# Two graph neural layers, the second integrated over twelve Euler steps

A Trainium2 kernel in raw Bass, and a series of changes to it. Each change is traced through the code, then its result is given.

The kernel turns the edge list into an adjacency matrix `adj` with one-hot matmuls, and a fallback block rebuilds it when a flag reports an overflow. A first layer aggregates neighbours, multiplies by `w0t`, adds the residual, normalises the rows and produces a starting `state`. The second layer runs `STEPS` = 12 steps over 7 chunks of 3 or 4 tiles: the tensor engine aggregates a chunk into one of two PSUM banks, the vector engine scales it into `agg` and splits it into two fp16 halves, and two projections with `gelu` between them feed a `tanh` and the state update. The tensor, scalar, vector and sync engines each run their own program, and within a block only counted semaphores such as `t_agg`, `t_alo`, `t_hid`, `t_gelu`, `t_hlo`, `t_out`, `t_pre` and `t_tanh` order them. The tensor engine issues the projections of one chunk in the middle of the aggregation of a later chunk, so the order of calls on each queue decides whether all the waits can be met.

## The inputs

The reference program's inputs, by name, type and shape:

~~~text
x: float32 [3125, 128]
src: int32 [50000]
dst: int32 [50000]
L0_gnn_W: float32 [128, 128]
L0_gnn_b: float32 [128]
L1_gnn_W_in: float32 [128, 128]
L1_gnn_b_in: float32 [128]
L1_gnn_W1: float32 [128, 256]
L1_gnn_b1: float32 [256]
L1_gnn_W2: float32 [256, 128]
L1_gnn_b2: float32 [128]
L1_gnn_clearance: float32 [1]
~~~

## The kernel

This version passes the check below. Parts that the changes do not touch are left out, as marked.

~~~python
from contextlib import ExitStack
import concourse.bass as bass
from concourse import mybir
ALU = mybir.AluOpType
ACT = mybir.ActivationFunctionType
AX = mybir.AxisListType
F32 = mybir.dt.float32
F16 = mybir.dt.float16
I32 = mybir.dt.int32
P = 128
STEPS = 12
DT = 6.0 / STEPS
EPS = 1e-5
LN_SCALE = 2.0 ** 11
J = 7
CH = 512
GROUPS = 26
STEPS_1 = 8
STEPS_2 = GROUPS // 2
CLASSES = 32
TILES = (4, 3, 4, 3, 4, 3, 4)
ds = bass.ds
def wait(eng, sem, value):
    if not (isinstance(value, int) and value <= 0):
        eng.wait_ge(sem, value)
# ... lines 26 to 32 left out
def graph_layers_kernel(nc, x, src, dst, W0, b0, W_in, b_in, W1, b1, W2, b2, clearance, out):
    N, D = x.shape
    E = src.shape[0]
    HID = W1.shape[1]
    KT = sum(TILES)
    EC = 2 * STEPS_1 * GROUPS
    WJ = 448
    NP = J * WJ
    WC = NP // CLASSES
    NCH = len(TILES)
    PW = KT * 2 * D
    K0 = [sum(TILES[:c]) for c in range(NCH)]
    assert E <= P * EC and D == P and WC <= P and CLASSES * WC == NP and N <= NP and HID == 2 * D and NP <= KT * P and KT * P - NP < P
    rdeg_dram = nc.dram_tensor("rdeg_scratch", [NP], F32, kind="Internal").ap()
    w_max_dram = nc.dram_tensor("w_max_scratch", [P * 3], F32, kind="Internal").ap()
    x_dram = nc.dram_tensor("x_scratch", [P, KT * D], F32, kind="Internal").ap()
    x1_dram = nc.dram_tensor("x1_scratch", [P, KT * D], F32, kind="Internal").ap()
# ... lines 50 to 57 left out
    PIECES = [list(pieces(c)) for c in range(NCH)]
    def piece_rows(dram, piece):
        row, n, _, _ = piece
        return dram[ds(row, n, CLASSES), :]
    def piece_tile(tiles, piece):
        _, n, p, tile = piece
        return tiles[p:p + n, tile, :]
    with ExitStack() as ctx:
        def sb(name, shape, dt=F32):
            return ctx.enter_context(nc.sbuf_tensor(name, shape, dt))
        def sem(name):
            return ctx.enter_context(nc.semaphore(name))
# ... lines 70 to 93 left out
        psum = ctx.enter_context(nc.psum_tensor("psum", [P, 8, CH], F32))
# ... lines 95 to 103 left out
        def pairs(v, n):
            return v.rearrange("p (u n t) -> p u n t", n=n, t=2)
# ... lines 106 to 155 left out
        def iota_over(n_pairs, n):
            return pairs(iota2, P)[:, 0:1, 0:n, :].broadcast_to([P, n_pairs, n, 2])
        def over_places(v, n):
            u = v.shape[1] // 2
            return v.rearrange("p (u o t) -> p u o t", o=1, t=2).broadcast_to([P, u, n, 2])
        def edge_rows(dram, tile):
            full = E // EC
            yield dram[0:full * EC].rearrange("(p c) -> p c", c=EC), tile[0:full, :]
# ... lines 164 to 181 left out
        N_XLOADS = sum(len(p) for p in PIECES)
        N_WLOADS = 9
        N_EDGES = 4
        PAD_SRC = -CLASSES * P * (KT + 1)
# ... lines 186 to 193 left out
        FLAGB = 4
        DEG = ps[J][:, 0:WJ]
        BANK_CLASSES = (5, 5, 5, 5, 4, 4, 4)
# ... lines 197 to 201 left out
        with nc.Block() as block:
            @block.sync
            def _(sp):
                sp.wait_ge(s_fill, 2)
                for dram, tile in ((src, src_i), (dst, dst_i)):
                    for part, rows_of_part in edge_rows(dram, tile):
                        sp.dma_start(rows_of_part, part).then_inc(s_edges, 16)
                sp.dma_start(w0_f32, W0).then_inc(s_w, 16)
                sp.dma_start(w_in, W_in).then_inc(s_w, 16)
                sp.dma_start(w1_f32, W1).then_inc(s_w, 16)
                sp.dma_start(w2_f32, W2.rearrange("(h p) n -> p h n", p=P)).then_inc(s_w, 16)
                for row, dram in ((b0_row, b0), (b2_row, b2), (b_in_row, b_in)):
                    sp.dma_start(row, dram.rearrange("(a n) -> a n", a=1).broadcast_to([P, D])).then_inc(s_w, 16)
                with nc.allow_non_contiguous_dma("bias columns"):
                    sp.dma_start(b1_col[:, :], b1.rearrange("(h p) -> p h", p=P)).then_inc(s_w, 16)
                    sp.dma_start(decay[:, 0:1], clearance.rearrange("(a n) -> a n", a=1).broadcast_to([P, 1])).then_inc(s_w, 16)
                sp.wait_ge(s_fill, 3)
                for c in range(0, NCH, 2):
                    for piece in PIECES[c]:
                        sp.dma_start(piece_tile(x_all, piece), piece_rows(x, piece)).then_inc(s_xall, 16)
                sp.wait_ge(s_xall, 16 * N_XLOADS)
                sp.dma_start(x_dram[:, :], parts[:, 0:PW].bitcast(F32)).then_inc(s_xkept, 16)
                sp.wait_ge(s_wm, 7)
                with nc.allow_non_contiguous_dma("three words a partition"):
                    sp.dma_start(w_max_dram.rearrange("(p c) -> p c", c=3), w_max[:, 6:9]).then_inc(s_wmout, 16)
                sp.wait_ge(s_wmout, 16)
                sp.dma_start(w_max_all, w_max_dram.rearrange("(a n) -> a n", a=1).broadcast_to([P, 3 * P]))\
                    .then_inc(s_wmall, 16)
            @block.gpsimd
            def _(pool):
                pool.memset(src_i, PAD_SRC).then_inc(s_fill, 1)
                pool.memset(dst_i, 0).then_inc(s_fill, 1)
                pool.memset(parts[:, 0:PW].bitcast(F32), 0.0).then_inc(s_fill, 1)
                pool.memset(one_column, 0.0).then_inc(s_fill, 1)
                pool.iota(pairs(iota2, P)[:, 0, :, :], [[1, P], [0, 2]], base=0, channel_multiplier=0,
                          allow_small_or_imprecise_dtypes=True).then_inc(s_iota, 1)
                pool.memset(ident[:, :], 0.0).then_inc(s_id, 1)
                pool.memset(tri, 1.0).then_inc(s_id, 1)
                pool.wait_ge(s_id, 2)
                pool.affine_select(out=ident[:, :], in_=ident[:, :], compare_op=ALU.not_equal, fill=1.0, base=0,
                                   pattern=[[-1, P]], channel_multiplier=1).then_inc(s_const, 1)
                pool.affine_select(out=tri, in_=tri, compare_op=ALU.is_ge, fill=0.0, base=-1,
                                   pattern=[[1, P]], channel_multiplier=-1).then_inc(s_tri, 1)
                pool.wait_ge(s_fill, 4)
                pool.memset(one_column[:, P:P + 1], 1.0).then_inc(s_zero, 1)
                pool.memset(zeros, 0.0).then_inc(s_zero, 1)
                pool.memset(all_ones, 1.0).then_inc(s_zero, 1)
            @block.scalar
            def _(act):
# ... lines 251 to 254 left out
                def copy_base(banks, cut, n, v, s_base, s_basec):
                    for chain in range(2):
                        for half in range(2):
                            act.wait_ge(s_base, 2 * chain + half + 1)
                            lo, hi = cut[half] * 2 * n, cut[half + 1] * 2 * n
                            nc.scalar.activation(v[:, chain * cut[2] * 2 * n + lo:chain * cut[2] * 2 * n + hi],
                                                 ps[banks[chain][half]][:, 0:hi - lo], ACT.Copy).then_inc(s_basec, 1)
                def copy_rank(table, g, u, rank, s_rank, s_rankc):
                    b, lo, hi = table[g]
                    act.wait_ge(s_rank, g + 1)
                    nc.scalar.activation(rank[:, lo * u:hi * u], ps[b][:, 0:(hi - lo) * u], ACT.Copy).then_inc(s_rankc, 1)
                copy_base(BASE1, PAIR1, KT, v1[0], p_base, p_basec)
                for g in range(len(RANK1)):
                    copy_rank(RANK1, g, U1, rank1, p_rank, p_rankc)
                act.wait_ge(s_xall, 16 * N_XLOADS)
                for k in range(KT):
                    wait(act, s_lnsum, k - 3)
                    nc.scalar.activation(ln_squares[:, k % 4, :], x_all[:, k, :], ACT.Copy,
                                         accum_out=ln_sum[:, k:k + 1]).then_inc(s_lnsum, 1)
# ... lines 274 to 276 left out
                for k in range(KT):
                    wait(act, s_lnsq, k - 3)
                    nc.scalar.activation(ln_squares[:, k % 4, :], x_all[:, k, :], ACT.Square,
                                         bias=ln_neg_mean[:, k:k + 1], accum_out=ln_sq[:, k:k + 1]).then_inc(s_lnsq, 1)
# ... lines 281 to 284 left out
                for g, (b, lo, hi) in enumerate(TAB1):
                    act.wait_ge(p_used, STEPS_1 * USES1)
                    act.wait_ge(q_key, 1)
                    wait(act, p_tabb, g)
                    nc.scalar.activation(
                        key_a.rearrange("p (g k) -> p g k", g=GROUPS)[:, lo:hi, 0:KT],
# ... lines 291 to 315 left out
            def _(dve):
                link = Chain(dve, s_cd)
                dve.wait_ge(s_edges, 16 * N_EDGES)
                dve.wait_ge(s_const, 1)
                nc.vector.tensor_copy(ident_f16[:, :], ident[:, :]).then_inc(s_id, 1)
                RE = 1.5 * 2.0 ** 23
                link(nc.vector.tensor_scalar(s_class, src_i, CLASSES - 1, None, ALU.bitwise_and))
# ... lines 323 to 343 left out
                def own_counts(oh, steps, n, v, s_basec, s_v, s_prod):
# ... lines 345 to 347 left out
                    def own(i):
                        wait(dve, s_v, min(i + 1, steps - 1))
                        nc.vector.tensor_tensor(here(i), here(i), v[i % 4], ALU.mult).then_inc(s_prod, 1)
                    for i in range(steps - 1):
                        wait(dve, s_v, i)
                        wait(dve, s_prod, i - 2)
                        nc.vector.tensor_tensor(v[(i + 1) % 4], v[i % 4], here(i), ALU.add).then_inc(s_v, 1)
                        if i >= 1:
# ... lines 356 to 358 left out
                def row_one_hots(i, rank, u, ring, s_row, s_used, uses):
                    wait(dve, s_used, (i - len(ring) + 1) * uses)
                    nc.vector.tensor_tensor(pairs(ring[i % len(ring)], P), over_places(rank[:, i * u:(i + 1) * u], P),
                                            iota_over(u // 2, P), ALU.is_equal).then_inc(s_row, 1)
                dve.wait_ge(p_oh, STEPS_1)
                values(tile_oh, tile_val, C1, KT, (a16, b16), p_val)
                dve.wait_ge(s_w0t, 1)
                nc.vector.tensor_copy(w0t, ps[7][:, 0:D]).then_inc(s_w0t, 1)
                small = Chain(dve, s_wm)
                dve.wait_ge(s_w, 16 * N_WLOADS)
                for i, w in enumerate((w1_f32, b1_col[:, :], w2_flat)):
                    small(nc.vector.tensor_reduce(w_max[:, i:i + 1], w, AX.X, ALU.max))
# ... lines 371 to 432 left out
                dve.wait_ge(s_flag, 3)
                nc.vector.tensor_scalar(flag_f16, flag, P - 0.5, None, ALU.is_gt).then_inc(s_flag, 1)
                dve.wait_ge(s_wmall, 16)
                small(nc.vector.tensor_reduce(w_max[:, 0:3], w_max_all.rearrange("p (q c) -> p c q", c=3), AX.X, ALU.max))
# ... lines 437 to 450 left out
                dve.wait_ge(s_flagsum, 1)
                nc.vector.tensor_copy(overflow[:, :], ps[FLAGB][:, 0:1]).then_inc(s_flagc, 1)
                dve.wait_ge(s_hi0, 1)
                nc.vector.tensor_tensor(ln_parts[:, :, 1, :], x_all, ln_parts[:, :, 0, :], ALU.subtract).then_inc(s_lo0, 1)
                dve.wait_ge(s_lo0, 1)
                dve.wait_ge(q_tabc, 2 * len(TAB2))
                for k in range(KT):
                    wait(dve, s_mused, (k - 1) * J)
                    row = slice(k * CLASSES, (k + 1) * CLASSES)
                    nc.vector.tensor_tensor(pairs(src_oh[k % 2], P), over_places(tab_low[:, row], P),
                                            iota_over(CLASSES // 2, P), ALU.is_equal).then_inc(s_soh, 1)
                    nc.vector.tensor_tensor(pairs(mid_oh[k % 2], WC), over_places(tab_mid[:, row], WC),
                                            iota_over(CLASSES // 2, WC), ALU.is_equal).then_inc(s_moh, 1)
            @block.tensor
            def _(pe):
                pe.wait_ge(s_tri, 1)
                pe.wait_ge(s_zero, 3)
                pe.wait_ge(s_id, 3)
                def counts(oh, steps, n, banks, cut, s_oh, s_base):
                    for chain in range(2):
                        for half in range(2):
                            lo, hi = cut[half] * 2 * n, cut[half + 1] * 2 * n
                            out_bank = ps[banks[chain][half]][:, 0:hi - lo]
                            for i in range(steps):
                                if chain == 0 and half == 0:
                                    pe.wait_ge(s_oh, i + 1)
                                for ch in range(2):
                                    at = (2 * i + ch) * cut[2] * 2 * n
                                    last = nc.tensor.matmul(out_bank, tri, oh[:, at + lo:at + hi],
                                                            start=(i == 0 and ch == 0),
                                                            stop=(chain == 0 and i == steps - 1 and ch == 1))
# ... lines 482 to 487 left out
                def ranks(oh, table, g, u, n, s_prod, s_rank):
                    b, lo, hi = table[g]
                    pe.wait_ge(s_prod, hi)
                    for place in range(n):
                        last = nc.tensor.matmul(ps[b][:, 0:(hi - lo) * u], eye,
                                                pairs(oh[:, lo * u * n:hi * u * n], n)[:, :, place, :],
                                                start=(place == 0), stop=(place == n - 1))
                    last.then_inc(s_rank, 1)
                def clear(table, n, before):
                    for g, (b, lo, hi) in enumerate(table):
                        before(b)
                        nc.tensor.matmul(ps[b][:, 0:(hi - lo) * n], eye, zeros[:, 0:(hi - lo) * n], start=True, stop=True)
                def place_rows(i, chain, item, u, at, ring, val, n, columns, table, s_used):
                    pair, t = u // 2, u % 2
                    b, o = bank_at(table, item)
                    v = val.rearrange("p (v u n t) -> p v u n t", v=2, n=n, t=2)[:, :, at // 2, :, t]
                    nc.tensor.matmul(ps[b][:, o * 2 * n:(o + 1) * 2 * n].rearrange("p (v n) -> p v n", v=2),
                                     pairs(ring[i % len(ring)], P)[:, pair, :, t], v, start=False, stop=True,
                                     skip_group_check=True).then_inc(s_used, 1)
                counts(tile_oh, STEPS_1, KT, BASE1, PAIR1, p_oh, p_base)
                pe.wait_ge(s_w, N_WLOADS * 16)
                nc.tensor.transpose(ps[7][:, 0:D], w0_f32, ident[:, :]).then_inc(s_w0t, 1)
                for g in range(len(RANK1)):
                    ranks(tile_oh, RANK1, g, U1, KT, p_prod, p_rank)
                def bank_read_1(b):
                    if b == 7:
                        pe.wait_ge(s_w0t, 2)
                    if b == 0:
                        pe.wait_ge(p_basec, 1)
                clear(TAB1, 2 * KT, bank_read_1)
                pe.wait_ge(p_val, 4)
                for i in range(STEPS_1):
                    pe.wait_ge(p_row, i + 1)
                    for u in range(U1):
                        place_rows(i, u // GROUPS, u % GROUPS, u, i * U1 + u, row_oh1, tile_val, KT, C1, TAB1, p_used)
                counts(class_oh, STEPS_2, CLASSES, BASE2, PAIR2, q_oh, q_base)
                pe.wait_ge(p_taba, len(TAB1))
                pe.wait_ge(p_tabb, len(TAB1))
                for g in range(len(RANK2)):
                    ranks(class_oh, RANK2, g, U2, CLASSES, q_prod, q_rank)
                clear(TAB2, 2 * CLASSES, lambda b: pe.wait_ge(q_basec, b) if b else None)
                pe.wait_ge(q_val, 4)
                for i in range(STEPS_2):
                    pe.wait_ge(q_row, i + 1)
                    for u in range(U2):
                        if u % (KT + 1) < KT:
                            place_rows(i, u // (KT + 1), u % (KT + 1), u, i * U2 + u, row_oh2, class_val, CLASSES, C2,
                                       TAB2, q_used)
                pe.wait_ge(s_flag, 4)
                pe.wait_ge(q_basec, 4)
                nc.tensor.matmul(ps[FLAGB][:, 0:1], all_ones, flag_f16, start=True, stop=True).then_inc(s_flagsum, 1)
                def degrees(k, j):
                    nc.tensor.matmul(DEG, sum_in_row[j], adj_block(k, j), start=False, stop=(k == KT - 1 and j == J - 1))
                pe.wait_ge(q_rankc, len(RANK2))
                nc.tensor.matmul(DEG, eye, zeros[:, 0:WJ], start=True, stop=False)
                pe.wait_ge(s_flagc, 1)
                for k in range(KT):
                    pe.wait_ge(s_soh, k + 1)
                    pe.wait_ge(s_moh, k + 1)
                    for j in range(J):
                        wait(pe, s_bankfree, (k - 1) * J + j + 1)
                        for i in range(CLASS0[j], CLASS0[j + 1]):
                            at = (i - CLASS0[j]) * WC
# ... lines 551 to 570 left out
        with nc.Block() as block:
            @block.sync
            def _(sp):
                with overflowed(sp):
                    sp.wait_ge(g_fill, 2)
                    for dram, tile in ((src, src_g), (dst, dst_g)):
                        for part, rows_of_part in edge_rows(dram, tile):
                            sp.dma_start(rows_of_part, part).then_inc(g_edges, 16)
            @block.gpsimd
            def _(pool):
                with overflowed(pool):
                    pool.memset(src_g, PAD_SRC).then_inc(g_fill, 1)
                    pool.memset(dst_g, 0).then_inc(g_fill, 1)
                    pool.memset(one_column_g, 0.0).then_inc(g_ones, 1)
                    pool.wait_ge(g_ones, 1)
                    pool.memset(one_column_g[:, P:P + 1], 1.0).then_inc(g_ones, 1)
                    pool.iota(iota_dst, [[1, NP]], base=-(NP // 2), channel_multiplier=0,
                              allow_small_or_imprecise_dtypes=True).then_inc(g_iota, 1)
                    pool.iota(iota_g, [[1, P]], base=0, channel_multiplier=0,
                              allow_small_or_imprecise_dtypes=True).then_inc(g_iota, 1)
            @block.vector
            def _(dve):
                with overflowed(dve):
                    link = Chain(dve, g_edge_f)
                    dve.wait_ge(g_edges, 64)
                    dve.wait_ge(g_iota, 2)
                    for whole, pos in ((src_g, src_f), (dst_g, dst_f)):
                        link(nc.vector.tensor_scalar(class_g, whole, CLASSES - 1, None, ALU.bitwise_and))
                        link(nc.vector.scalar_tensor_tensor(pos, class_g, float(CLASSES * WC - 1), whole,
                                                            ALU.mult, ALU.add))
                        link(nc.vector.tensor_scalar(pos, pos, 1.0 / CLASSES, None, ALU.mult))
                    link(nc.vector.tensor_scalar(dst_f, dst_f, float(-(NP // 2)), None, ALU.add))
                    dve.sem_inc(s_evac, 1)
                    with dve.Fori(0, KT) as k:
                        with dve.Fori(0, EC) as c:
                            n = k * EC + c
                            dve.wait_ge(s_ohused, n + 1)
                            nc.vector.tensor_scalar(onehot_dst[:, ds((n % 2) * NP, NP)], iota_dst,
                                                    dst_f[:, ds(c, 1)], None, ALU.is_equal)
                            nc.vector.tensor_scalar(onehot_src[:, ds((n % 2) * P, P)], iota_g, src_f[:, ds(c, 1)],
                                                    None, ALU.is_equal).then_inc(s_oh, 1)
                        dve.wait_ge(s_oh, (k + 1) * EC)
                        nc.vector.tensor_scalar(src_f, src_f, float(-P), None, ALU.add).then_inc(s_rel, 1)
                        dve.wait_ge(s_rel, k + 1)
                        dve.wait_ge(s_ohused, 2 + (k + 1) * EC)
                        for i in range(J):
                            last = nc.vector.tensor_copy(adj[:, ds(k * NP + WJ * i, WJ)], ps[i][:, 0:WJ])
                        last.then_inc(s_evac, 1)
            @block.tensor
            def _(pe):
                with overflowed(pe):
                    pe.sem_inc(s_ohused, 2)
                    def products(k, c, start, stop):
                        n = k * EC + c
                        pe.wait_ge(s_oh, n + 1)
                        for i in range(J):
                            last = nc.tensor.matmul(ps[i][:, 0:WJ], onehot_src[:, ds((n % 2) * P, P)],
                                                    onehot_dst[:, ds((n % 2) * NP + WJ * i, WJ)], start=start, stop=stop)
                        last.then_inc(s_ohused, 1)
                        return last
                    with pe.Fori(0, KT) as k:
                        pe.wait_ge(s_evac, k + 1)
                        products(k, 0, True, False)
                        with pe.Fori(1, EC - 1) as c:
                            products(k, c, False, False)
                        products(k, EC - 1, False, True)
                    pe.wait_ge(s_evac, KT + 1)
                    pe.wait_ge(g_ones, 2)
                    nc.tensor.matmul(DEG, one_column_g[:, 0:P], adj[:, 0:WJ], start=True, stop=False)
                    with pe.Fori(0, KT) as k:
                        for j in range(J):
                            nc.tensor.matmul(DEG, one_column_g[:, P - j:2 * P - j], adj[:, ds(k * NP + j * WJ, WJ)],
                                             start=False, stop=False)
                    nc.tensor.matmul(DEG, one_column_g[:, 0:P], adj[:, 0:WJ], start=False, stop=True)
        LAST = STEPS - 1
# ... lines 646 to 653 left out
        def cols(c):
            return slice(K0[c] * P, min((K0[c] + TILES[c]) * P, NP))
        def width(c):
            return min(TILES[c] * P, NP - K0[c] * P)
        def nodes(c):
            return TILES[c] * D
# ... lines 660 to 668 left out
        HALVES = ((0, 0), (1, 0), (0, 1))
# ... lines 670 to 680 left out
        Y, LNT, INB = ps[6], ps[7], ps[5]
        HIDB, OUTB = (ps[2], ps[3]), ps[4]
        def bank_of(n):
            return ps[n % 2]
        with nc.Block() as block:
            @block.sync
            def _(sp):
                for c in range(NCH):
                    wait(sp, u_add, c)
                    sp.dma_start(x_buf[:, 0:nodes(c)], tiles_of(x_dram, c)).then_inc(u_xin, 16)
                    if c == 0:
                        sp.wait_ge(s_rdeg, 1)
                        sp.dma_start(rdeg_dram.rearrange("(j m) -> j m", j=J), rdeg_rows).then_inc(s_rdegout, 16)
                        sp.wait_ge(s_rdegout, 16)
                        sp.dma_start(rdeg[:, :], rdeg_dram.rearrange("(a n) -> a n", a=1).broadcast_to([P, NP]))\
                            .then_inc(s_rdegall, 16)
                    sp.wait_ge(u_x1, c + 1)
                    sp.dma_start(tiles_of(x1_dram, c), x1_buf[:, 0:nodes(c)]).then_inc(u_x1out, 16)
                sp.wait_ge(u_x1out, 16 * NCH)
                sp.wait_ge(t_agg, LAST * NCH)
                sp.dma_start(x1_all, x1_dram[:, :]).then_inc(t_x1, 16)
                n = 0
                for c in range(NCH):
                    sp.wait_ge(t_fin, c + 1)
                    for piece in PIECES[c]:
                        sp.dma_start(piece_rows(out, piece), piece_tile(x1_all.rearrange("p (k d) -> p k d", k=KT), piece))\
                            .then_inc(t_store, 16)
                        n += 1
                sp.wait_ge(t_store, 16 * n)
            @block.tensor
            def _(pe):
                def aggregate(n, t, c, before=None, after=None):
                    for k in range(KT):
                        if before is not None:
                            before(k)
                        for h in range(2):
                            at = (t % 2) * PW + (2 * k + h) * D
                            last = nc.tensor.matmul(bank_of(n)[:, 0:width(c)], parts[:, at:at + D],
                                                    adj[:, k * NP + cols(c).start:k * NP + cols(c).stop],
                                                    start=(k == 0 and h == 0), stop=(k == KT - 1 and h == 1))
                        if after is not None:
                            after(k)
                    return last
                def product(c):
                    pe.wait_ge(u_sum, c + 1)
                    wait(pe, u_x1, c)
                    for i in range(TILES[c]):
                        last = nc.tensor.matmul(Y[:, i * D:(i + 1) * D], agg[:, i * P:(i + 1) * P], w0t,
                                                start=True, stop=True)
                    last.then_inc(u_y, 1)
                def normed_to_features(c):
                    pe.wait_ge(u_ln, c + 1)
                    wait(pe, u_lntc, c)
                    for i in range(TILES[c]):
                        last = nc.tensor.transpose(LNT[:, i * P:(i + 1) * P], normed[:, i * D:(i + 1) * D], ident[:, :])
                    last.then_inc(u_lnt, 1)
                def input_product(c):
                    pe.wait_ge(u_lntc, c + 1)
                    wait(pe, u_pre, c)
                    for i in range(TILES[c]):
                        last = nc.tensor.matmul(INB[:, i * D:(i + 1) * D], lnt_buf[:, i * P:(i + 1) * P], w_in,
                                                start=True, stop=True)
                    last.then_inc(u_in, 1)
                for c in range(NCH):
                    def after(k, c=c):
                        if c >= 1 and k == 2:
                            product(c - 1)
                        if c >= 2 and k == 4:
                            normed_to_features(c - 2)
                        if c >= 2 and k == 10:
                            input_product(c - 2)
                    wait(pe, u_sum, c - 1)
                    aggregate(c, 1, c, after=after).then_inc(u_agg, 1)
                def project_up(n, c):
                    pe.wait_ge(t_alo, n + 1)
                    wait(pe, t_gelu, 2 * n)
                    for half in range(2):
                        for i, (hw, ha) in enumerate(HALVES):
                            last = nc.tensor.matmul(HIDB[half][:, 0:width(c)], w1_half[hw][:, half * P:(half + 1) * P],
                                                    agg_half[ha][:, 0:width(c)], start=(i == 0), stop=(i == 2))
                        last.then_inc(t_hid, 1)
                def project_down(n, c):
                    wait(pe, t_pre, n)
                    pe.wait_ge(t_hlo, 2 * n + 2)
                    for a in range(TILES[c]):
                        for half in range(2):
                            for i, (hw, ha) in enumerate(HALVES):
                                last = nc.tensor.matmul(OUTB[:, a * D:(a + 1) * D], hid_half[half][ha][:, a * P:(a + 1) * P],
                                                        w2_half[hw][:, half, :], start=(half == 0 and i == 0),
                                                        stop=(half == 1 and i == 2))
                    last.then_inc(t_out, 1)
                UP = 5
                def down_at(c):
                    return 13 if c == 0 else 16 if c == NCH - 1 else 19
                for t in range(STEPS):
                    for c in range(NCH):
                        n = t * NCH + c
                        def before(k, t=t, c=c):
                            if c == 0 and k in K0:
                                if t == 0:
                                    pe.wait_ge(u_lo, K0.index(k) + 1)
                                else:
                                    pe.wait_ge(t_parts, (t - 1) * NCH + K0.index(k) + 1)
                        def after(k, n=n, c=c):
                            if n == 0:
                                if k == 2:
                                    product(NCH - 1)
                                if k == 4:
                                    normed_to_features(NCH - 2)
                                if k == 10:
                                    input_product(NCH - 2)
                                if k == K0[NCH - 1] - 1:
                                    normed_to_features(NCH - 1)
                                    input_product(NCH - 1)
                            else:
                                if k == UP:
                                    project_up(n - 1, (c - 1) % NCH)
                                if k == down_at(c):
                                    project_down(n - 1, (c - 1) % NCH)
                        if n < 2:
                            pe.wait_ge(u_sum, NCH - 1 + n)
                        else:
                            pe.wait_ge(t_aggs, n - 1)
                        aggregate(NCH + n, t, c, before, after).then_inc(t_agg, 1)
                project_up(STEPS * NCH - 1, NCH - 1)
                project_down(STEPS * NCH - 1, NCH - 1)
            @block.scalar
            def _(act):
                def features(c):
                    act.wait_ge(u_lnt, c + 1)
                    wait(act, u_in, c)
                    nc.scalar.activation(lnt_buf[:, 0:nodes(c)], LNT[:, 0:nodes(c)], ACT.Copy).then_inc(u_lntc, 1)
                def variance(c):
                    act.wait_ge(u_mean, c + 1)
                    for i in range(TILES[c]):
                        ins = nc.scalar.activation(squares[:, i * D:(i + 1) * D], x1_buf[:, i * D:(i + 1) * D], ACT.Square,
                                                   bias=stat[:, 1, i:i + 1], accum_out=stat[:, 2, i:i + 1])
                    ins.then_inc(u_sq, 1)
                    act.wait_ge(u_sq, c + 1)
                    nc.scalar.activation(stat[:, 3, 0:TILES[c]], stat[:, 2, 0:TILES[c]], ACT.Copy, scale=1.0 / D,
                                         bias=EPS).then_inc(u_var, 1)
                    act.wait_ge(u_var, c + 1)
                    nc.scalar.activation(stat[:, 4, 0:TILES[c]], stat[:, 3, 0:TILES[c]], ACT.Sqrt).then_inc(u_root, 1)
                def normalize(c):
                    act.wait_ge(u_inv, c + 1)
                    wait(act, u_lnt, c)
                    for i in range(TILES[c]):
                        ins = nc.scalar.activation(normed[:, i * D:(i + 1) * D], x1_buf[:, i * D:(i + 1) * D], ACT.Relu,
                                                   scale=stat[:, 5, i:i + 1], bias=stat[:, 6, i:i + 1])
                    ins.then_inc(u_ln, 1)
                def first_state(c):
                    act.wait_ge(u_pre, c + 1)
                    nc.scalar.activation(tiles_of(state, c), pre_buf[:, 0:nodes(c)], ACT.Tanh).then_inc(u_st, 1)
                for c in range(NCH):
                    if c >= 1:
                        features(c - 1)
                    variance(c)
                    if c >= 1:
                        first_state(c - 1)
                    normalize(c)
                features(NCH - 1)
                first_state(NCH - 1)
                def gelu(t, c):
                    n = t * NCH + c
                    for half in range(2):
                        act.wait_ge(t_hid, 2 * n + 1 + half)
                        wait(act, t_hlo, 2 * n - 1 + half)
                        nc.scalar.activation(hid[half][:, 0:width(c)], HIDB[half][:, 0:width(c)], ACT.Gelu,
                                             bias=b1_col[:, half:half + 1], scale=gelu_scale[:, t:t + 1]).then_inc(t_gelu, 1)
                def tanh(t, c):
                    act.wait_ge(t_pre, t * NCH + c + 1)
                    nc.scalar.activation(diff[:, 0:nodes(c)], diff[:, 0:nodes(c)], ACT.Tanh).then_inc(t_tanh, 1)
                for t in range(STEPS):
                    gelu(t, 0)
                    for c in range(1, NCH - 1):
                        tanh(t, c - 1)
                        gelu(t, c)
                    tanh(t, NCH - 2)
                    gelu(t, NCH - 1)
                    tanh(t, NCH - 1)
            @block.vector
            def _(dve):
                def residual(c):
                    n = nodes(c)
                    dve.wait_ge(u_agg, c + 1)
                    wait(dve, u_y, c)
                    nc.vector.tensor_scalar(agg[:, 0:width(c)], bank_of(c)[:, 0:width(c)], 1.0 / LN_SCALE, None, ALU.mult)\
                        .then_inc(u_sum, 1)
                    dve.wait_ge(u_y, c + 1)
                    dve.wait_ge(u_xin, 16 * (c + 1))
                    wait(dve, u_x1out, 16 * c)
                    wait(dve, u_ln, c)
                    nc.vector.tensor_tensor(x1_buf[:, 0:n], Y[:, 0:n], x_buf[:, 0:n], ALU.add).then_inc(u_add, 1)
                    dve.wait_ge(u_add, c + 1)
# ... lines 875 to 880 left out
                def add_bias(c):
                    dve.wait_ge(u_in, c + 1)
                    wait(dve, u_st, c)
                    nc.vector.tensor_tensor(by_tile(pre_buf[:, 0:nodes(c)], c), by_tile(INB[:, 0:nodes(c)], c),
                                            row_over(b_in_row, c), ALU.add).then_inc(u_pre, 1)
# ... lines 886 to 894 left out
                def first_halves(c):
                    dve.wait_ge(u_st, c + 1)
                    s = by_tile(tiles_of(state, c), c)
                    nc.vector.tensor_scalar(half_tiles(0, c, 0), s, scale[:, 0:1], None, ALU.mult).then_inc(u_hi, 1)
                    dve.wait_ge(u_hi, c + 1)
                    nc.vector.scalar_tensor_tensor(half_tiles(0, c, 1), s, scale[:, 0:1], half_tiles(0, c, 0),
                                                   ALU.mult, ALU.subtract).then_inc(u_lo, 1)
                link = Chain(dve, u_cf)
                nc.vector.tensor_scalar(rdeg_rows, DEG[0:J, :], 1.0, None, ALU.max).then_inc(s_degmax, 1)
                dve.wait_ge(s_degmax, 1)
                nc.vector.reciprocal(rdeg_rows, rdeg_rows).then_inc(s_rdeg, 1)
                for c in range(NCH):
                    residual(c)
                    if c >= 1:
                        add_bias(c - 1)
                    inverse_root(c)
                    if c >= 1:
                        first_halves(c - 1)
                add_bias(NCH - 1)
                first_halves(NCH - 1)
                def mean(t, c):
                    n = t * NCH + c
                    w = width(c)
                    dve.wait_ge(t_agg, n + 1)
                    nc.vector.tensor_tensor(agg[:, 0:w], bank_of(NCH + n)[:, 0:w], rdeg[:, cols(c)], ALU.mult)\
                        .then_inc(t_aggs, 1)
                    dve.wait_ge(t_aggs, n + 1)
                    wait(dve, t_hid, 2 * n)
                    nc.vector.tensor_copy(agg_half[0][:, 0:w], agg[:, 0:w]).then_inc(t_ahi, 1)
                    dve.wait_ge(t_ahi, n + 1)
                    nc.vector.tensor_tensor(agg_half[1][:, 0:w], agg[:, 0:w], agg_half[0][:, 0:w], ALU.subtract)\
                        .then_inc(t_alo, 1)
                def split_hidden(t, c):
                    n = t * NCH + c
                    w = width(c)
                    wait(dve, t_out, n)
                    for half in range(2):
                        hi, lo = hid_half[half]
                        dve.wait_ge(t_gelu, 2 * n + 1 + half)
                        nc.vector.tensor_scalar(hi[:, 0:w], hid[half][:, 0:w], mlp_scale[:, 1:2], None, ALU.mult)\
                            .then_inc(t_hhi, 1)
                        dve.wait_ge(t_hhi, 2 * n + 1 + half)
                        nc.vector.scalar_tensor_tensor(lo[:, 0:w], hid[half][:, 0:w], mlp_scale[:, 1:2], hi[:, 0:w],
                                                       ALU.mult, ALU.subtract).then_inc(t_hlo, 1)
                def before_tanh(t, c):
                    dve.wait_ge(t_out, t * NCH + c + 1)
                    nc.vector.scalar_tensor_tensor(by_tile(diff[:, 0:nodes(c)], c), by_tile(OUTB[:, 0:nodes(c)], c),
                                                   out_unscale[:, :], row_over(b2_row, c), ALU.mult, ALU.add).then_inc(t_pre, 1)
                def update(t, c):
                    n = t * NCH + c
                    s, d = tiles_of(state, c), diff[:, 0:nodes(c)]
                    dve.wait_ge(t_tanh, n + 1)
                    nc.vector.scalar_tensor_tensor(d, s, decay[:, 1:2], d, ALU.mult, ALU.add).then_inc(t_cs, 1)
                    dve.wait_ge(t_cs, n + 1)
                    nc.vector.scalar_tensor_tensor(s, d, DT, s, ALU.mult, ALU.add).then_inc(t_state, 1)
                    dve.wait_ge(t_state, n + 1)
                    if t == LAST:
                        dve.wait_ge(t_x1, 16)
                        nc.vector.tensor_tensor(tiles_of(x1_all, c), tiles_of(x1_all, c), s, ALU.add).then_inc(t_fin, 1)
                        return
                    hi, lo = half_tiles(t + 1, c, 0), half_tiles(t + 1, c, 1)
                    nc.vector.tensor_scalar(hi, by_tile(s, c), scale[:, t + 1:t + 2], None, ALU.mult).then_inc(t_shi, 1)
                    dve.wait_ge(t_shi, n + 1)
                    nc.vector.scalar_tensor_tensor(lo, by_tile(s, c), scale[:, t + 1:t + 2], hi, ALU.mult, ALU.subtract)\
                        .then_inc(t_parts, 1)
                dve.wait_ge(s_rdegall, 16)
                dve.wait_ge(u_x1out, 16 * NCH)
                for t in range(STEPS):
                    mean(t, 0)
                    split_hidden(t, 0)
                    for c in range(1, NCH - 1):
                        mean(t, c)
                        before_tanh(t, c - 1)
                        update(t, c - 1)
                        split_hidden(t, c)
                    before_tanh(t, NCH - 2)
                    update(t, NCH - 2)
                    mean(t, NCH - 1)
                    split_hidden(t, NCH - 1)
                    before_tanh(t, NCH - 1)
                    update(t, NCH - 1)
_INS = ['x', 'src', 'dst', 'L0_gnn_W', 'L0_gnn_b', 'L1_gnn_W_in', 'L1_gnn_b_in', 'L1_gnn_W1', 'L1_gnn_b1', 'L1_gnn_W2',
        'L1_gnn_b2', 'L1_gnn_clearance']
def kernel(**inputs):
# ... lines 979 to 984 left out
    for name in _INS:
        a = _np.ascontiguousarray(inputs[name])
        arrays[f"in_{name}"] = a
        args.append(nc.dram_tensor(f"in_{name}", a.shape, _mybir.dt.from_np(a.dtype), kind="ExternalInput").ap())
    shape = inputs['x'].shape
    args.append(nc.dram_tensor("out_0", shape, _mybir.dt.float32, kind="ExternalOutput").ap())
# ... lines 991 to 994 left out
~~~

## The check

Each version is built for the chip and then run in the instruction-level simulator with its race detector on. The run must end, and the outputs must be finite and agree with the reference within bounds. A version can fail by a data race (a PSUM bank conflict among them), a semaphore race, a deadlock, NaN or inf, wrong values, a read of memory that it has not written, or a refusal by the build. The simulator fills memory that was never written with NaN and refuses most reads of bytes that still belong to an earlier tile.

## Change 1, to the kernel above

This one passes the check and is taken as given; some later changes start from it.

~~~diff
--- before.py
+++ after.py
@@ -709,8 +709,8 @@
                 sp.wait_ge(t_store, 16 * n)
             @block.tensor
             def _(pe):
-                def aggregate(n, t, c, before=None, after=None):
-                    for k in range(KT):
+                def aggregate(n, t, c, before=None, after=None, tiles=range(KT)):
+                    for k in tiles:
                         if before is not None:
                             before(k)
                         for h in range(2):
~~~

## Change 2, to the kernel above

~~~diff
--- before.py
+++ after.py
@@ -852,7 +852,9 @@
                     nc.scalar.activation(diff[:, 0:nodes(c)], diff[:, 0:nodes(c)], ACT.Tanh).then_inc(t_tanh, 1)
                 for t in range(STEPS):
                     gelu(t, 0)
-                    for c in range(1, NCH - 1):
+                    gelu(t, 1)
+                    tanh(t, 0)
+                    for c in range(2, NCH - 1):
                         tanh(t, c - 1)
                         gelu(t, c)
                     tanh(t, NCH - 2)
~~~

The change makes the scalar engine issue `gelu(t, 1)` before `tanh(t, 0)` in every step and leaves the other engines' orders as they were. Two things are to be checked: whether the `t_hid` and `t_hlo` counts that `gelu(t, 1)` waits for can be reached without `t_tanh` from `tanh(t, 0)`, and whether the vector engine's wait for `t_tanh` in `update(t, 0)` is reached with no cycle of waits.

`project_up` begins with `pe.wait_ge(t_alo, n + 1)` and `wait(pe, t_gelu, 2 * n)`. For chunk 1 of step 0 it stands at `k == UP` in the aggregation of chunk 2 and needs `t_alo` at 2 and `t_gelu` at 2. `mean(0, 1)` gives the first and stands ahead of `update(0, 0)` on the vector queue; `gelu(0, 0)` gives the second. `gelu(0, 1)` then waits for `t_hid` at 3 and 4 from that projection and for `t_hlo` at 1 and 2 from `split_hidden(0, 0)`, which also protects `hid`. None of these counts needs `t_tanh`.

`update(0, 0)` waits for `t_tanh` at 1. `tanh(0, 0)` needs `t_pre` at 1 from `before_tanh(0, 0)`, which precedes `update(0, 0)` and takes `t_out` at 1 from `project_down` of chunk 0. That call sits at `k` 19 of chunk 1's aggregation and needs only `t_hlo` at 2. So `gelu(0, 1)` ends, `tanh(0, 0)` runs, `update(0, 0)` continues, and `split_hidden(0, 1)` finds `t_gelu` at 4. Each further step adds 7 or 14 to these counts, and no circle closes.

Verdict: it passes the check.

Result: the version passed the check.

## Change 3, to the kernel above

~~~diff
--- before.py
+++ after.py
@@ -916,6 +916,7 @@
                     n = t * NCH + c
                     w = width(c)
                     dve.wait_ge(t_agg, n + 1)
+                    wait(dve, t_alo, n)
                     nc.vector.tensor_tensor(agg[:, 0:w], bank_of(NCH + n)[:, 0:w], rdeg[:, cols(c)], ALU.mult)\
                         .then_inc(t_aggs, 1)
                     dve.wait_ge(t_aggs, n + 1)
~~~

The change adds a wait for `t_alo` at `n` in `mean`, before the vector engine writes `agg`. Two things are to be checked: whether `t_alo` always reaches `n` through instructions that the vector queue issued before this wait, and whether the readers of `agg` and `agg_half` remain ordered against the writes that follow in `mean`.

`mean` ends in the subtract that carries `.then_inc(t_alo, 1)`, so each call adds one. The vector program calls it for `c` = 0, then over `range(1, NCH - 1)`, then for `NCH - 1`, so exactly `n` calls stand before the call numbered `n`. The Trainium skill's page "PSUM — Partial Sum Buffer" gives VectorE a strict FIFO queue; when the queue reaches the new wait, those `n` subtracts have passed their own waits and need only finish. At `n` = 0 the helper `wait` emits nothing.

`agg` is read by the copy and the subtract of the earlier `mean`. The subtract itself stood behind `t_ahi`, which covers the copy, and `t_alo` at `n` covers the subtract. `product(NCH - 1)` also reads `agg`; it precedes the matmul that raises `t_agg` to 1, and the same page has matmuls complete in program order. `agg_half` is read by `project_up`, whose two halves each raise `t_hid`. The copy keeps `wait(dve, t_hid, 2 * n)`, and the subtract that writes `agg_half[1]` follows it through `t_ahi`.

Verdict: it passes the check.

Result: the version passed the check.

## Change 4, on top of change 1

~~~diff
--- before.py
+++ after.py
@@ -769,39 +769,59 @@
                                                         w2_half[hw][:, half, :], start=(half == 0 and i == 0),
                                                         stop=(half == 1 and i == 2))
                     last.then_inc(t_out, 1)
-                UP = 5
-                def down_at(c):
-                    return 13 if c == 0 else 16 if c == NCH - 1 else 19
+                EARLY, LATE = range(K0[NCH - 1]), range(K0[NCH - 1], KT)
+                def state_halves(t, c):
+                    if t == 0:
+                        pe.wait_ge(u_lo, c + 1)
+                    else:
+                        pe.wait_ge(t_parts, (t - 1) * NCH + c + 1)
+                HOOKS = {2: ((4, project_up, 0), (10, project_up, 1), (14, project_down, 0), (23, project_down, 1)),
+                         3: ((8, project_up, 2), (20, project_down, 2)),
+                         4: ((5, project_up, 3), (19, project_down, 3)),
+                         5: ((5, project_up, 4), (19, project_down, 4)),
+                         6: ((5, project_up, 5), (16, project_down, 5))}
                 for t in range(STEPS):
-                    for c in range(NCH):
-                        n = t * NCH + c
-                        def before(k, t=t, c=c):
-                            if c == 0 and k in K0:
-                                if t == 0:
-                                    pe.wait_ge(u_lo, K0.index(k) + 1)
-                                else:
-                                    pe.wait_ge(t_parts, (t - 1) * NCH + K0.index(k) + 1)
-                        def after(k, n=n, c=c):
-                            if n == 0:
-                                if k == 2:
-                                    product(NCH - 1)
-                                if k == 4:
-                                    normed_to_features(NCH - 2)
-                                if k == 10:
-                                    input_product(NCH - 2)
-                                if k == K0[NCH - 1] - 1:
-                                    normed_to_features(NCH - 1)
-                                    input_product(NCH - 1)
-                            else:
-                                if k == UP:
-                                    project_up(n - 1, (c - 1) % NCH)
-                                if k == down_at(c):
-                                    project_down(n - 1, (c - 1) % NCH)
+                    n0 = t * NCH
+                    def first(k, t=t):
+                        if k in K0:
+                            state_halves(t, K0.index(k))
+                    def beside_first(k, t=t, n0=n0):
+                        if t == 0:
+                            if k == 2:
+                                product(NCH - 1)
+                            if k == 4:
+                                normed_to_features(NCH - 2)
+                            if k == 10:
+                                input_product(NCH - 2)
+                        else:
+                            if k == 5:
+                                project_up(n0 - 1, NCH - 1)
+                            if k == 14:
+                                project_down(n0 - 1, NCH - 1)
+                    def beside_second(k, t=t):
+                        if t == 0:
+                            if k == 4:
+                                normed_to_features(NCH - 1)
+                            if k == 11:
+                                input_product(NCH - 1)
+                    for c, beside in ((0, beside_first), (1, beside_second)):
+                        n = n0 + c
                         if n < 2:
                             pe.wait_ge(u_sum, NCH - 1 + n)
                         else:
                             pe.wait_ge(t_aggs, n - 1)
-                        aggregate(NCH + n, t, c, before, after).then_inc(t_agg, 1)
+                        aggregate(NCH + n, t, c, first if c == 0 else None, beside, EARLY)
+                    state_halves(t, NCH - 1)
+                    for c in range(2):
+                        aggregate(NCH + n0 + c, t, c, tiles=LATE).then_inc(t_agg, 1)
+                    for c in range(2, NCH):
+                        n = n0 + c
+                        def after(k, n0=n0, c=c):
+                            for tile, part_of, chunk in HOOKS[c]:
+                                if k == tile:
+                                    part_of(n0 + chunk, chunk)
+                        pe.wait_ge(t_aggs, n - 1)
+                        aggregate(NCH + n, t, c, None, after).then_inc(t_agg, 1)
                 project_up(STEPS * NCH - 1, NCH - 1)
                 project_down(STEPS * NCH - 1, NCH - 1)
             @block.scalar
@@ -852,7 +872,9 @@
                     nc.scalar.activation(diff[:, 0:nodes(c)], diff[:, 0:nodes(c)], ACT.Tanh).then_inc(t_tanh, 1)
                 for t in range(STEPS):
                     gelu(t, 0)
-                    for c in range(1, NCH - 1):
+                    gelu(t, 1)
+                    tanh(t, 0)
+                    for c in range(2, NCH - 1):
                         tanh(t, c - 1)
                         gelu(t, c)
                     tanh(t, NCH - 2)
@@ -961,8 +983,12 @@
                 dve.wait_ge(u_x1out, 16 * NCH)
                 for t in range(STEPS):
                     mean(t, 0)
+                    mean(t, 1)
                     split_hidden(t, 0)
-                    for c in range(1, NCH - 1):
+                    split_hidden(t, 1)
+                    before_tanh(t, 0)
+                    update(t, 0)
+                    for c in range(2, NCH - 1):
                         mean(t, c)
                         before_tanh(t, c - 1)
                         update(t, c - 1)
~~~

The change splits the aggregations of chunks 0 and 1 into `EARLY` and `LATE` tiles, moves the projections of chunks 0 to 5 to `HOOKS`, and pairs the first two chunks on the scalar and vector engines. Two things are to be checked: whether the waits among `project_up`, `project_down`, `gelu` and `split_hidden` form no cycle, and whether the write of `agg` in `mean(t, 1)` is ordered after the last read of `agg` in `mean(t, 0)`.

`HOOKS[2]` runs `project_up` for chunks 0 and 1 at `k` 4 and 10, then `project_down` at 14 and 23. In step 0 the first needs `t_alo` 1; the second needs `t_alo` 2 and `t_gelu` 2, from `mean(0, 1)` and `gelu(0, 0)`. `split_hidden(0, 0)` raises `t_hlo` to 2, which admits `gelu(0, 1)` and the first `project_down`. Its `t_out` 1 admits `split_hidden(0, 1)` and `before_tanh(0, 0)`, whose `t_hlo` 4 and `t_pre` 1 admit the second. These waits form no circle.

The last read of `agg` in `mean(0, 0)` is the subtract that raises `t_alo`. The next vector operation is the multiply of `mean(0, 1)`, which writes 384 of the 512 columns being read, behind `dve.wait_ge(t_agg, n + 1)`. `t_agg` 2 comes from chunk 1's `LATE` matmuls, and the tensor engine first waits for `t_alo` only later, in `HOOKS[2]`. The `t_ahi` wait covers the copy alone, and `wait(dve, t_hid, 2 * n)` follows the write. Under "VectorE: DVE Perf Modes", the Trainium skill calls the gap between operations start-to-start, not a fence. The write races with the read.

Verdict: it fails with a data race.

Result: the version failed with a data race.

~~~text
RaceCondition: Single-core race (core 0)
WRITE(agg) without proper synchronization with prior op READ(agg) which is DVE instruction #302, but this WRITE is only synchronized with DVE instructions through #301.
Prior Instruction I-12771 : DVE TensorTensor wait:S[t_ahi]>=1 out=[dt.float16@work_set+512:[[6144, 128], [1, 512]]] in=[dt.float32@agg_set:[[512, 128], [1, 512]], dt.float16@work_set:[[6144, 128], [1, 512]]] op=AluOpType.subtract  update:S[t_alo]++1
Current Instruction I-12773 : DVE TensorTensor wait:S[t_agg]>=2 out=[dt.float32@agg_set:[[512, 128], [1, 384]]] in=[dt.float32@psum_set:[[4096, 128], [1, 384]], dt.float32@rdeg_set+512:[[3136, 128], [1, 384]]] op=AluOpType.mult  update:S[t_aggs]++1
~~~

## Change 5, on top of change 1

~~~diff
--- before.py
+++ after.py
@@ -769,39 +769,59 @@
                                                         w2_half[hw][:, half, :], start=(half == 0 and i == 0),
                                                         stop=(half == 1 and i == 2))
                     last.then_inc(t_out, 1)
-                UP = 5
-                def down_at(c):
-                    return 13 if c == 0 else 16 if c == NCH - 1 else 19
+                EARLY, LATE = range(K0[NCH - 1]), range(K0[NCH - 1], KT)
+                def state_halves(t, c):
+                    if t == 0:
+                        pe.wait_ge(u_lo, c + 1)
+                    else:
+                        pe.wait_ge(t_parts, (t - 1) * NCH + c + 1)
+                HOOKS = {2: ((4, project_up, 0), (10, project_up, 1), (14, project_down, 0), (23, project_down, 1)),
+                         3: ((8, project_up, 2), (20, project_down, 2)),
+                         4: ((5, project_up, 3), (19, project_down, 3)),
+                         5: ((5, project_up, 4), (19, project_down, 4)),
+                         6: ((5, project_up, 5), (16, project_down, 5))}
                 for t in range(STEPS):
-                    for c in range(NCH):
-                        n = t * NCH + c
-                        def before(k, t=t, c=c):
-                            if c == 0 and k in K0:
-                                if t == 0:
-                                    pe.wait_ge(u_lo, K0.index(k) + 1)
-                                else:
-                                    pe.wait_ge(t_parts, (t - 1) * NCH + K0.index(k) + 1)
-                        def after(k, n=n, c=c):
-                            if n == 0:
-                                if k == 2:
-                                    product(NCH - 1)
-                                if k == 4:
-                                    normed_to_features(NCH - 2)
-                                if k == 10:
-                                    input_product(NCH - 2)
-                                if k == K0[NCH - 1] - 1:
-                                    normed_to_features(NCH - 1)
-                                    input_product(NCH - 1)
-                            else:
-                                if k == UP:
-                                    project_up(n - 1, (c - 1) % NCH)
-                                if k == down_at(c):
-                                    project_down(n - 1, (c - 1) % NCH)
+                    n0 = t * NCH
+                    def first(k, t=t):
+                        if k in K0:
+                            state_halves(t, K0.index(k))
+                    def beside_first(k, t=t, n0=n0):
+                        if t == 0:
+                            if k == 2:
+                                product(NCH - 1)
+                            if k == 4:
+                                normed_to_features(NCH - 2)
+                            if k == 10:
+                                input_product(NCH - 2)
+                        else:
+                            if k == 5:
+                                project_up(n0 - 1, NCH - 1)
+                            if k == 14:
+                                project_down(n0 - 1, NCH - 1)
+                    def beside_second(k, t=t):
+                        if t == 0:
+                            if k == 4:
+                                normed_to_features(NCH - 1)
+                            if k == 11:
+                                input_product(NCH - 1)
+                    for c, beside in ((0, beside_first), (1, beside_second)):
+                        n = n0 + c
                         if n < 2:
                             pe.wait_ge(u_sum, NCH - 1 + n)
                         else:
                             pe.wait_ge(t_aggs, n - 1)
-                        aggregate(NCH + n, t, c, before, after).then_inc(t_agg, 1)
+                        aggregate(NCH + n, t, c, first if c == 0 else None, beside, EARLY)
+                    state_halves(t, NCH - 1)
+                    for c in range(2):
+                        aggregate(NCH + n0 + c, t, c, tiles=LATE).then_inc(t_agg, 1)
+                    for c in range(2, NCH):
+                        n = n0 + c
+                        def after(k, n0=n0, c=c):
+                            for tile, part_of, chunk in HOOKS[c]:
+                                if k == tile:
+                                    part_of(n0 + chunk, chunk)
+                        pe.wait_ge(t_aggs, n - 1)
+                        aggregate(NCH + n, t, c, None, after).then_inc(t_agg, 1)
                 project_up(STEPS * NCH - 1, NCH - 1)
                 project_down(STEPS * NCH - 1, NCH - 1)
             @block.scalar
@@ -852,7 +872,9 @@
                     nc.scalar.activation(diff[:, 0:nodes(c)], diff[:, 0:nodes(c)], ACT.Tanh).then_inc(t_tanh, 1)
                 for t in range(STEPS):
                     gelu(t, 0)
-                    for c in range(1, NCH - 1):
+                    gelu(t, 1)
+                    tanh(t, 0)
+                    for c in range(2, NCH - 1):
                         tanh(t, c - 1)
                         gelu(t, c)
                     tanh(t, NCH - 2)
@@ -916,6 +938,7 @@
                     n = t * NCH + c
                     w = width(c)
                     dve.wait_ge(t_agg, n + 1)
+                    wait(dve, t_alo, n)
                     nc.vector.tensor_tensor(agg[:, 0:w], bank_of(NCH + n)[:, 0:w], rdeg[:, cols(c)], ALU.mult)\
                         .then_inc(t_aggs, 1)
                     dve.wait_ge(t_aggs, n + 1)
@@ -961,8 +984,12 @@
                 dve.wait_ge(u_x1out, 16 * NCH)
                 for t in range(STEPS):
                     mean(t, 0)
+                    mean(t, 1)
                     split_hidden(t, 0)
-                    for c in range(1, NCH - 1):
+                    split_hidden(t, 1)
+                    before_tanh(t, 0)
+                    update(t, 0)
+                    for c in range(2, NCH - 1):
                         mean(t, c)
                         before_tanh(t, c - 1)
                         update(t, c - 1)
~~~

The change splits the aggregations of chunks 0 and 1 into `EARLY` and `LATE` tiles, moves projections to `HOOKS`, pairs those chunks on the scalar and vector engines, and adds a `t_alo` wait in `mean`. Two things are to be checked: whether the `t_alo` wait orders each write of `agg` after the previous `mean`'s reads, and whether the waits among `HOOKS`, `gelu` and `split_hidden` form no cycle.

`wait(dve, t_alo, n)` now stands before the multiply that writes `agg`. `t_alo` rises by one when a subtract completes, and `n` calls of `mean` precede the call numbered `n`, so the count `n` needs all `n` subtracts. Each subtract started behind `t_ahi`, so the copy had read `agg` too. `mean(0, 1)` needs `t_alo` 1, which `mean(0, 0)` supplies ahead of it on the same queue.

In `HOOKS[2]` of step 0, `project_up` for chunk 0 needs `t_alo` 1 and leads to `t_gelu` 2; with `t_alo` 2 that admits chunk 1 and `t_hid` 4. `split_hidden(0, 0)` gives `t_hlo` 2, then `project_down` gives `t_out` 1. `gelu(0, 1)`, placed before `tanh(0, 0)`, needs only `t_hid` 4 and `t_hlo` 2, so `split_hidden(0, 1)` reaches `t_hlo` 4 and `before_tanh(0, 0)` reaches `t_pre` 1, which the second `project_down` needs.

`HOOKS[3]` to `HOOKS[6]` serve one chunk each, `c - 1`, after its aggregation. Except in the last step, chunk 6 is served at `k` 5 and 14 of chunk 0's aggregation in the next step, before `state_halves(t, NCH - 1)` waits for its update.

Verdict: it passes the check.

Result: the version passed the check.

## Change 6, on top of change 5

~~~diff
--- before.py
+++ after.py
@@ -872,9 +872,7 @@
                     nc.scalar.activation(diff[:, 0:nodes(c)], diff[:, 0:nodes(c)], ACT.Tanh).then_inc(t_tanh, 1)
                 for t in range(STEPS):
                     gelu(t, 0)
-                    gelu(t, 1)
-                    tanh(t, 0)
-                    for c in range(2, NCH - 1):
+                    for c in range(1, NCH - 1):
                         tanh(t, c - 1)
                         gelu(t, c)
                     tanh(t, NCH - 2)
@@ -938,7 +936,6 @@
                     n = t * NCH + c
                     w = width(c)
                     dve.wait_ge(t_agg, n + 1)
-                    wait(dve, t_alo, n)
                     nc.vector.tensor_tensor(agg[:, 0:w], bank_of(NCH + n)[:, 0:w], rdeg[:, cols(c)], ALU.mult)\
                         .then_inc(t_aggs, 1)
                     dve.wait_ge(t_aggs, n + 1)
@@ -984,12 +981,8 @@
                 dve.wait_ge(u_x1out, 16 * NCH)
                 for t in range(STEPS):
                     mean(t, 0)
-                    mean(t, 1)
                     split_hidden(t, 0)
-                    split_hidden(t, 1)
-                    before_tanh(t, 0)
-                    update(t, 0)
-                    for c in range(2, NCH - 1):
+                    for c in range(1, NCH - 1):
                         mean(t, c)
                         before_tanh(t, c - 1)
                         update(t, c - 1)
~~~

The change returns the scalar and vector engines to one chunk at a time and removes the `t_alo` wait from `mean`, while the tensor engine keeps its split aggregations and `HOOKS`. Two things are to be checked: whether each write of `agg` in `mean` is ordered after the previous `mean`'s reads by the remaining waits, and whether the projections in `HOOKS[2]` get their counts without a cycle.

Every `mean` after the first now follows `split_hidden` of the previous chunk on the vector queue. For chunk 0 of step 0 that call waits for `t_gelu` up to 2. `gelu(0, 0)` raises `t_gelu` only after `t_hid` from `project_up`, which begins with `pe.wait_ge(t_alo, n + 1)`, here 1. `t_alo` is raised by the subtract, the last reader of `agg`, and the subtract's `t_ahi` wait covers the copy. So `mean(0, 1)` writes `agg` behind the chain `t_alo` 1, `t_hid` 2, `t_gelu` 2. The chain repeats for each later chunk, and `mean(t, 0)` follows `split_hidden(t - 1, NCH - 1)` in the same way.

In `HOOKS[2]`, `project_up` for chunk 1 at `k` 10 needs `t_alo` 2 and `t_gelu` 2; `mean(0, 1)` needs from other engines only `t_agg` 2 and `t_hid` 2 and stands before `update(0, 0)`. `project_down` for chunk 0 at 14 needs `t_hlo` 2 and gives `t_out` 1, then `before_tanh(0, 0)` gives `t_pre` 1. `tanh(0, 0)` needs nothing else, so the update passes. `gelu(0, 1)` follows with `t_hid` 4, `split_hidden(0, 1)` reaches `t_hlo` 4, and the call at 23 runs.

Verdict: it passes the check.

Result: the version passed the check.
